# Scratch buffer and ordering of the adjacency value check on the Scalar engine

A Trainium2 kernel in raw Bass, reviewed for correctness before it was run.

## The reference

~~~python
import numpy as np
import jax
import jax.numpy as jnp
def _softmax(x, axis=-1):
    return jax.nn.softmax(x, axis=axis)
def _gelu(x):
    return jax.nn.gelu(x, approximate=True)
def _silu(x):
    return jax.nn.silu(x)
def _sigmoid(x):
    return jax.nn.sigmoid(x)
def _layernorm(x, axis=-1, eps=1e-05):
    m = jnp.mean(x, axis=axis, keepdims=True)
    v = jnp.var(x, axis=axis, keepdims=True)
    return (x - m) / jnp.sqrt(v + eps)
def _scatter_add(tgt, idx, src, axis=0):
    return tgt.at[idx].add(src)
def _segment_sum(src, seg, n):
    return jax.ops.segment_sum(src, seg, n)
kernel_name = 'mk_adj_resnorm_d1_adj_r2_bf5a75'
def setup_inputs(seed: int=0):
    np.random.seed(seed)
    _w = jnp.asarray
    def _rec_inputs():
        import jax
        import jax.numpy as jnp
        _gk = jax.random.key(seed)
        x = -0.0002928 + 1 * jax.random.normal(jax.random.fold_in(_gk, 1), (8, 1024, 128), jnp.float32)
        _a = jax.random.bernoulli(jax.random.fold_in(_gk, 2), 0.0078125, (8, 1024, 1024))
        _a = jnp.logical_or(_a, jnp.swapaxes(_a, -1, -2))
        _a = jnp.logical_or(_a, jnp.eye(1024, dtype=bool))
        adj = _a.astype(jnp.int32)
        return (x, adj)
    x, adj = _rec_inputs()
    def _L0_gnn_setup():
        import jax, jax.numpy as jnp
        import numpy as np
        B, N, D_IN, D_OUT, R = (8, 1024, 128, 128, 4)
        key = jax.random.key(seed)
        k1, k2, k3, k4 = jax.random.split(key, 4)
        x = jax.random.normal(k1, (B, N, D_IN), dtype=jnp.float32)
        adj = jnp.zeros((1,), dtype=jnp.float32)
        relation = jax.random.randint(k2, (B, N, N), 0, R + 1, dtype=jnp.int32)
        weight = jax.random.normal(k3, (R, D_IN, D_OUT), dtype=jnp.float32) * 0.05
        bias = jax.random.normal(k4, (D_OUT,), dtype=jnp.float32) * 0.05
        return {'x': x, 'adj': adj, 'relation': relation, 'weight': weight, 'bias': bias}
    _L0_gnn_all = _L0_gnn_setup()
    _L0_gnn_in = {k: v for k, v in _L0_gnn_all.items() if k in ('adj', 'weight', 'bias')}
    del _L0_gnn_all
    return {'x': x, 'adj': adj, 'L0_gnn_adj': _L0_gnn_in['adj'], 'L0_gnn_weight': _L0_gnn_in['weight'], 'L0_gnn_bias': _L0_gnn_in['bias']}
def reference(x, adj, L0_gnn_adj, L0_gnn_weight, L0_gnn_bias):
    import jax
    import jax.numpy as jnp
    def _L0_gnn_ref(x, adj, relation, weight, bias):
        import jax, jax.numpy as jnp
        import numpy as np
        B, N, D_IN, D_OUT, R = (8, 1024, 128, 128, 4)
        rel_ids = jnp.arange(1, weight.shape[0] + 1, dtype=relation.dtype)
        masks = (relation[None] == rel_ids[:, None, None, None]).astype(x.dtype)
        h = jnp.einsum('rbnm,bmd->rbnd', masks, x)
        y = jnp.einsum('rbnd,rdo->bno', h, weight)
        return y + bias
    x = _layernorm(x + _L0_gnn_ref(x, L0_gnn_adj, adj, L0_gnn_weight, L0_gnn_bias), axis=-1)
    return x
_drawn_inputs = setup_inputs
def setup_inputs(seed=0):
    import zlib
    import numpy as np
    out = dict(_drawn_inputs(seed))
    spreads = {}
    factors = {'L0_gnn_bias': 2.706}
    for name, (base, spread) in spreads.items():
        noise = np.random.default_rng([zlib.crc32(name.encode()), seed]).standard_normal(out[name].shape)
        drawn = base * np.exp(spread * noise) if base else spread * noise
        out[name] = jnp.asarray(drawn.astype(out[name].dtype))
    for name, factor in factors.items():
        out[name] = (out[name] * factor).astype(out[name].dtype)
    return out
~~~

## The kernel before

This version failed with a data race:

~~~text
RaceCondition: Single-core race (core 0)
WRITE(junk) without proper synchronization with prior op WRITE(junk) which is Activation instruction #2, but this WRITE is only synchronized with Activation instructions through #0.
Prior Instruction I-282 : ACT Activation wait:S[adj_loaded00]>=16 out=[dt.bfloat16@junk_set:[[2048, 128], [1, 2048]], dt.float32@squares_set:[[32, 128], [1, 1]]] in=[dt.int32@adj_sb_set:[[24576, 128], [1, 2048]], dt.float32@minus_set:[[1, 128], [1, 1]], 2, 0] func=ActivationFunctionType.Square  update:S[pairs_checked]++1
Current Instruction I-284 : ACT Activation wait:S[adj_loaded01]>=16 out=[dt.bfloat16@junk_set:[[2048, 128], [1, 2048]], dt.float32@squares_set+1:[[32, 128], [1, 1]]] in=[dt.int32@adj_sb_set+2048:[[24576, 128], [1, 2048]], dt.float32@minus_set:[[1, 128], [1, 1]], 2, 0] func=ActivationFunctionType.Square  update:S[pairs_checked]++1
~~~

~~~python
from contextlib import ExitStack
import concourse.bass as bass
from concourse import mybir
P = 128
FP32 = mybir.dt.float32
BF16 = mybir.dt.bfloat16
FP16 = mybir.dt.float16
INT32 = mybir.dt.int32
UINT16 = mybir.dt.uint16
ALU = mybir.AluOpType
ACT = mybir.ActivationFunctionType
AX = mybir.AxisListType
EPS = 1e-5
TOP = 14
SPAN = 2.0 ** 14
LEAST = 2.0 ** -100
EXPONENT = 0x7F800000
class Group:
    def __init__(self, b, first, count, index, place):
        self.b, self.first, self.count, self.index, self.place = b, first, count, index, place
        self.bank = index % 2
        self.units = range(first, first + count)
        self.us = slice(first, first + count)
        self.cols = slice(first * P, (first + count) * P)
class Rows:
    def __init__(self, b, first, count, index):
        self.b, self.first, self.count, self.index = b, first, count, index
        self.units = range(first, first + count)
        self.us = slice(first, first + count)
def adj_resnorm_kernel(nc, x, adj, weight, bias, out):
    B, N, D = x.shape
    R = weight.shape[0]
    J = N // P
    S = 8
    K = J // S
    PAIRS = J // 2
    GU = 4
    T_BANKS = 4
    ADJ_SLOTS = 3
    X_SLOTS = 4
    assert J == 8 and R > 1 and B >= 4 and D == P and S % 2 == 0
    x_d = x.rearrange("b (k p s) d -> b p k s d", p=P, s=S)
    adj_d = adj.rearrange("b (k p s) m -> b p k s m", p=P, s=S)
    out_d = out.rearrange("b (k p s) d -> b p k s d", p=P, s=S)
    def rows_of(view, b, first, count):
        k, s = divmod(first, S)
        if count >= S:
            return view[b, :, k:k + count // S, :, :]
        return view[b, :, k, s:s + count, :]
    def units_of(tile, first, count):
        part = tile[:, first:first + count, :]
        return part.rearrange("p (k s) d -> p k s d", s=S) if count >= S else part
    groups = []
    for b in range(B):
        for place, (first, count) in enumerate([(0, 4), (4, 4)] if b < B - 1 else [(0, 4), (4, 2), (6, 2)]):
            groups.append(Group(b, first, count, len(groups), place))
    sets = [Rows(b, 0, J, b) for b in range(B - 1)] + [Rows(B - 1, 0, 4, B - 1), Rows(B - 1, 4, 4, B)]
    STEADY = 2 * (B - 1)
    def last_group_of(b):
        return 2 * b + 1 if b < B - 1 else 2 * b + 2
    def group_of(b, u):
        return 2 * b + u // GU
    def unit_no(b, u):
        return J * b + u
    def pair_no(b, k):
        return PAIRS * b + k
    ctx = ExitStack()
    with ctx:
        def sb(name, shape, dt):
            return ctx.enter_context(nc.sbuf_tensor(name, shape, dt))
        def pb(name, shape, dt):
            return ctx.enter_context(nc.psum_tensor(name, shape, dt))
        def sem(name):
            return ctx.enter_context(nc.semaphore(name))
        ident = sb("ident", [P, P], BF16)
        ones = sb("ones", [P, 1], FP32)
        minus = sb("minus", [P, 1], FP32)
        eps = sb("eps", [P, 1], FP32)
        bias_sb = sb("bias_sb", [P, D], FP32)
        w_sb = sb("w_sb", [P, R, D], FP32)
        adj_sb = sb("adj_sb", [P, ADJ_SLOTS, J, N], INT32)
        junk = sb("junk", [P, 2, N], BF16)
        mask_t = sb("mask_t", [P, 2, J, N], BF16)
        x_sb = sb("x_sb", [P, X_SLOTS, J, D], FP32)
        x_up = sb("x_up", [P, J, D], FP32)
        x_hi = sb("x_hi", [P, 2, J, D], FP16)
        x_lo = sb("x_lo", [P, 2, J, D], FP16)
        row_max = sb("row_max", [P, B, J], FP32)
        largest = sb("largest", [P, B], FP32)
        power = sb("power", [P, 1], FP32)
        down = sb("down", [P, B], FP32)
        up = sb("up", [P, B], FP32)
        h_all = sb("h_all", [P, R, GU * P], FP32)
        rows = sb("rows", [P, 2, J, D], FP32)
        stats = sb("stats", [P, J, 6], FP32)
        gap = sb("gap", [P, J], FP32)
        within = sb("within", [P, J], FP32)
        mean2 = sb("mean2", [P, J], FP32)
        spread = sb("spread", [P, J], FP32)
        std = sb("std", [P, J], FP32)
        guess = sb("guess", [P, J], FP32)
        square = sb("square", [P, J], FP32)
        half = sb("half", [P, J], FP32)
        rstd = sb("rstd", [P, 2, J], FP32)
        shift = sb("shift", [P, 2, J], FP32)
        squares = sb("squares", [P, B * PAIRS], FP32)
        far = sb("far", [P, B, J], FP32)
        odd = sb("odd", [P, 2], FP32)
        worst = sb("worst", [P, 1], FP32)
        found = sb("found", [P, 1], FP32)
        again = sb("again", [1, 1], INT32)
        ids_t = [pb(f"ids_t{n}", [P, J, P], BF16) for n in range(T_BANKS)]
        h_ps = [pb(f"h_ps{n}", [P, GU * P], FP32) for n in range(2)]
        y_ps = [pb(f"y_ps{n}", [P, GU, D], FP32) for n in range(2)]
        low = adj_sb.bitcast(BF16) if hasattr(adj_sb, "bitcast") else adj_sb[:, :, :, :].bitcast(BF16)
        s_w = sem("weights_loaded")
        s_bias = sem("bias_loaded")
        s_x = [sem(f"x_loaded{n}") for n in range(X_SLOTS)]
        s_adj = [[sem(f"adj_loaded{slot}{k}") for k in range(PAIRS)] for slot in range(ADJ_SLOTS)]
        s_out = [sem(f"rows_stored{side}") for side in range(2)]
        s_last = sem("last_rows_stored")
        s_zero = sem("ident_zeroed")
        s_ident = sem("ident_ready")
        s_const = sem("constants_ready")
        s_tr = sem("units_transposed")
        s_mask = sem("units_masked")
        s_check = sem("pairs_checked")
        s_scale = sem("batches_scaled")
        s_up = sem("x_scaled")
        s_hi = sem("hi_ready")
        s_lo = sem("lo_ready")
        s_xb = sem("xb_ready")
        s_prod = sem("groups_multiplied")
        s_h = sem("h_copied")
        s_y = sem("groups_projected")
        s_sum = sem("groups_summed")
        s_var = sem("variances_ready")
        s_std = sem("std_ready")
        s_rstd = sem("rstd_ready")
        s_half = sem("rows_times_rstd")
        s_norm = sem("rows_normalised")
        s_aside = sem("last_rows_normalised_by_act")
        s_done = sem("last_rows_normalised_by_dve")
        s_found = sem("found_ready")
        s_count = sem("count_ready")
        s_again = sem("again_ready")
        first_pass = ExitStack()
        block = first_pass.enter_context(nc.Block())
        @block.sync
        def _(sp):
            def load_x(b):
                slot = b % X_SLOTS
                if b >= X_SLOTS:
                    sp.wait_ge(s_sum, last_group_of(b - X_SLOTS) + 1)
                sp.dma_start(units_of(x_sb[:, slot], 0, J), rows_of(x_d, b, 0, J)).then_inc(s_x[slot], 16)
            def load_adj(b, k):
                slot = b % ADJ_SLOTS
                if b >= ADJ_SLOTS:
                    sp.wait_ge(s_tr, unit_no(b - ADJ_SLOTS, 2 * k + 1) + 1)
                    sp.wait_ge(s_check, pair_no(b - ADJ_SLOTS, k) + 1)
                sp.dma_start(adj_sb[:, slot, 2 * k:2 * k + 2, :], rows_of(adj_d, b, 2 * k, 2)).then_inc(s_adj[slot][k], 16)
            def store(r, signal):
                sp.dma_start(rows_of(out_d, r.b, r.first, r.count),
                             units_of(rows[:, r.b % 2], r.first, r.count)).then_inc(signal, 16)
            load_x(0)
            load_adj(0, 0)
            sp.dma_start(w_sb[:, 0, :], weight[0]).then_inc(s_w, 16)
            sp.dma_start(bias_sb[:, :], bias.rearrange("(a d) -> a d", a=1).to_broadcast([P, D])).then_inc(s_bias, 16)
            load_adj(0, 1)
            load_x(1)
            load_adj(0, 2)
            load_adj(0, 3)
            for k in range(PAIRS):
                load_adj(1, k)
            load_x(2)
            for k in range(PAIRS):
                load_adj(2, k)
            load_x(3)
            for b in range(B - 1):
                if b + 3 < B:
                    load_adj(b + 3, 0)
                    load_adj(b + 3, 1)
                if b >= 2:
                    sp.wait_ge(s_norm, b - 2 + 1)
                    store(sets[b - 2], s_out[b % 2])
                if b + 3 < B:
                    load_adj(b + 3, 2)
                    load_adj(b + 3, 3)
                if b >= 1 and b + 3 < B:
                    load_x(b + 3)
            for r in sets[B - 3:]:
                sp.wait_ge(s_norm, r.index + 1)
                if r.index == B - 1:
                    sp.wait_ge(s_aside, 1)
                if r.index == B:
                    sp.wait_ge(s_aside, 2)
                    sp.wait_ge(s_done, 1)
                store(r, s_last)
            for side in range(2):
                sp.wait_ge(s_out[side], 16 * len([b for b in range(B - 3) if b % 2 == side]))
            sp.wait_ge(s_last, 16 * len(sets[B - 3:]))
        @block.gpsimd
        def _(pool):
            nc.gpsimd.memset(ident[:, :], 0.0).then_inc(s_zero, 1)
            pool.wait_ge(s_zero, 1)
            nc.gpsimd.affine_select(out=ident[:, :], in_=ident[:, :], compare_op=ALU.not_equal, fill=1.0,
                                    base=0, pattern=[[-1, P]], channel_multiplier=1).then_inc(s_ident, 1)
            def scale_x(b):
                pool.wait_ge(s_scale, b + 1)
                if b >= 1:
                    pool.wait_ge(s_lo, b)
                nc.gpsimd.tensor_tensor(x_up[:, :], x_sb[:, b % X_SLOTS],
                                        up[:, b:b + 1].unsqueeze(2).to_broadcast([P, J, D]),
                                        ALU.mult).then_inc(s_up, 1)
            def split_lo(b):
                pool.wait_ge(s_up, b + 1)
                pool.wait_ge(s_hi, b + 1)
                if b >= 2:
                    pool.wait_ge(s_prod, last_group_of(b - 2) + 1)
                nc.gpsimd.tensor_tensor(x_lo[:, b % 2], x_up[:, :], x_hi[:, b % 2],
                                        ALU.subtract).then_inc(s_lo, 1)
            def add_bias(b):
                pool.wait_ge(s_lo, b + 1)
                nc.gpsimd.tensor_tensor(x_sb[:, b % X_SLOTS], x_sb[:, b % X_SLOTS],
                                        bias_sb[:, :].unsqueeze(1).to_broadcast([P, J, D]),
                                        ALU.add).then_inc(s_xb, 1)
            def normalise(r, count):
                pool.wait_ge(s_rstd, r.index + 1)
                us = slice(r.first, r.first + count)
                part = rows[:, r.b % 2, us, :]
                wide = [P, count, D]
                nc.gpsimd.tensor_tensor(part, part, rstd[:, r.b % 2, us].unsqueeze(2).to_broadcast(wide),
                                        ALU.mult).then_inc(s_half, 1)
                pool.wait_ge(s_half, r.index + 1)
                nc.gpsimd.tensor_tensor(part, part, shift[:, r.b % 2, us].unsqueeze(2).to_broadcast(wide),
                                        ALU.add).then_inc(s_norm, 1)
            scale_x(0)
            split_lo(0)
            pool.wait_ge(s_bias, 16)
            add_bias(0)
            for b in range(B):
                if b + 1 < B:
                    scale_x(b + 1)
                    split_lo(b + 1)
                    add_bias(b + 1)
                if b >= 1:
                    normalise(sets[b - 1], J)
            normalise(sets[B - 1], 2)
            normalise(sets[B], 1)
        @block.scalar
        def _(act):
            def check(b, k):
                slot = b % ADJ_SLOTS
                act.wait_ge(s_adj[slot][k], 16 * (b // ADJ_SLOTS + 1))
                at = pair_no(b, k)
                nc.scalar.activation(junk[:, :, :], adj_sb[:, slot, 2 * k:2 * k + 2, :], ACT.Square,
                                     scale=2.0, bias=minus[:, 0:1],
                                     accum_out=squares[:, at:at + 1]).then_inc(s_check, 1)
            def split_hi(b):
                act.wait_ge(s_scale, b + 1)
                if b >= 2:
                    act.wait_ge(s_prod, last_group_of(b - 2) + 1)
                nc.scalar.activation(x_hi[:, b % 2], x_sb[:, b % X_SLOTS], ACT.Copy,
                                     scale=up[:, b:b + 1]).then_inc(s_hi, 1)
            def copy_h(g):
                act.wait_ge(s_prod, g.index + 1)
                nc.scalar.activation(h_all[:, g.bank, 0:g.count * P], h_ps[g.bank][:, 0:g.count * P], ACT.Copy).then_inc(s_h, 1)
            def root(r):
                act.wait_ge(s_var, r.index + 1)
                nc.scalar.activation(std[:, r.us], spread[:, r.us], ACT.Sqrt, bias=eps[:, 0:1]).then_inc(s_std, 1)
            def normalise(r, units):
                act.wait_ge(s_rstd, r.index + 1)
                for u in units:
                    last = nc.scalar.activation(rows[:, r.b % 2, u, :], rows[:, r.b % 2, u, :], ACT.Identity,
                                                bias=shift[:, r.b % 2, u:u + 1], scale=rstd[:, r.b % 2, u:u + 1])
                last.then_inc(s_aside, 1)
            act.preload_act_table(ACT.Sqrt)
            act.wait_ge(s_const, 1)
            split_hi(0)
            check(0, 0)
            check(0, 1)
            for g in groups[:STEADY]:
                b = g.b
                if g.index >= 1:
                    copy_h(groups[g.index - 1])
                if g.place == 1 and b >= 1:
                    root(sets[b - 1])
                if g.place == 0:
                    split_hi(b + 1)
                    check(b, 2)
                    check(b, 3)
                else:
                    check(b + 1, 0)
                    check(b + 1, 1)
            last, a, c, d = groups[STEADY - 1:]
            copy_h(last)
            check(a.b, 2)
            check(a.b, 3)
            root(sets[B - 2])
            for g in (a, c, d):
                copy_h(g)
            for r in sets[B - 1:]:
                root(r)
            normalise(sets[B - 1], sets[B - 1].units[2:])
            normalise(sets[B], sets[B].units[1:3])
        @block.tensor
        def _(pe):
            def transpose_unit(b, u):
                slot = b % ADJ_SLOTS
                if u % 2 == 0:
                    pe.wait_ge(s_adj[slot][u // 2], 16 * (b // ADJ_SLOTS + 1))
                bank = ids_t[u % T_BANKS]
                if unit_no(b, u) >= T_BANKS:
                    pe.wait_ge(s_mask, unit_no(b, u) - T_BANKS + 1)
                words = adj_sb[:, slot, u, :].bitcast(BF16).rearrange("p (k q s t) -> p k s t q", k=K, q=P, s=S, t=2)
                for j in range(J):
                    last = nc.tensor.transpose(bank[:, j, :], words[:, j // S, j % S, 0, :], ident[:, :])
                last.then_inc(s_tr, 1)
            def products(g, n, of):
                todo = [(j, part) for part in (x_hi, x_lo) for j in range(J)]
                lo, hi = len(todo) * n // of, len(todo) * (n + 1) // of
                if n == 0:
                    pe.wait_ge(s_mask, unit_no(g.b, g.units[-1]) + 1)
                    pe.wait_ge(s_hi, g.b + 1)
                    if g.index >= 2:
                        pe.wait_ge(s_h, g.index - 1)
                if lo <= J < hi:
                    pe.wait_ge(s_lo, g.b + 1)
                for j, part in todo[lo:hi]:
                    last = nc.tensor.matmul(h_ps[g.bank][:, 0:g.count * P], part[:, g.b % 2, j, :],
                                            mask_t[:, g.b % 2, j, g.cols], start=(j == 0 and part is x_hi),
                                            stop=(j == J - 1 and part is x_lo))
                if hi == len(todo):
                    last.then_inc(s_prod, 1)
            def project(g):
                pe.wait_ge(s_h, g.index + 1)
                if g.index >= 2:
                    pe.wait_ge(s_sum, g.index - 1)
                for n in range(g.count):
                    last = nc.tensor.matmul(y_ps[g.bank][:, n, :], h_all[:, g.bank, n * P:(n + 1) * P], w_sb[:, 0, :],
                                            start=True, stop=True)
                last.then_inc(s_y, 1)
            pe.wait_ge(s_ident, 1)
            for u in range(GU):
                transpose_unit(0, u)
            pe.wait_ge(s_w, 16)
            for g in groups[:STEADY + 1]:
                b = g.b
                coming = [(b, GU + n) if g.place == 0 else (b + 1, n) for n in range(GU)]
                products(g, 0, GU)
                transpose_unit(*coming[0])
                products(g, 1, GU)
                transpose_unit(*coming[1])
                if g.index >= 1:
                    project(groups[g.index - 1])
                transpose_unit(*coming[2])
                products(g, 2, GU)
                transpose_unit(*coming[3])
                products(g, 3, GU)
            a, c, d = groups[STEADY:]
            products(c, 0, 1)
            project(a)
            products(d, 0, 1)
            project(c)
            project(d)
            pe.wait_ge(s_found, 1)
            nc.tensor.matmul(ids_t[0][0:1, 0, 0:2].bitcast(FP32), found[:, :], ones[:, :],
                             start=True, stop=True).then_inc(s_count, 1)
        @block.vector
        def _(dve):
            s_rm, s_mx, s_pw, s_dn = (sem(n) for n in ("row_max_ready", "largest_ready", "power_ready", "down_ready"))
            s_far, s_far2, s_odd = (sem(n) for n in ("far_ready", "far_nonzero", "odd_ready"))
            s_st = sem("stats_ready")
            s_gap, s_gap2, s_within = (sem(n) for n in ("gap_ready", "gap_squared", "within_ready"))
            s_worst = sem("worst_ready")
            s_n = [sem(f"root{n}") for n in range(4)]
            def scale_maxima(b):
                slot = b % X_SLOTS
                dve.wait_ge(s_x[slot], 16 * (b // X_SLOTS + 1))
                nc.vector.tensor_reduce(row_max[:, b, :], x_sb[:, slot], AX.X, ALU.max,
                                        apply_absolute_value=True).then_inc(s_rm, 1)
            def scale_largest(b):
                dve.wait_ge(s_rm, b + 1)
                nc.vector.tensor_reduce(largest[:, b:b + 1], row_max[:, b, :], AX.X, ALU.max).then_inc(s_mx, 1)
            def scale_power(b):
                dve.wait_ge(s_mx, b + 1)
                nc.vector.tensor_scalar(power[:, :].bitcast(INT32), largest[:, b:b + 1].bitcast(INT32), EXPONENT, None,
                                        ALU.bitwise_and).then_inc(s_pw, 1)
            def scale_down(b):
                dve.wait_ge(s_pw, b + 1)
                nc.vector.tensor_scalar(down[:, b:b + 1], power[:, :], LEAST, 2.0 ** -TOP, ALU.max, ALU.mult).then_inc(s_dn, 1)
            def scale_up(b):
                dve.wait_ge(s_dn, b + 1)
                nc.vector.reciprocal(up[:, b:b + 1], down[:, b:b + 1]).then_inc(s_scale, 1)
            def mask_unit(b, u):
                dve.wait_ge(s_tr, unit_no(b, u) + 1)
                if b >= 2:
                    dve.wait_ge(s_prod, group_of(b - 2, u) + 1)
                nc.vector.tensor_scalar(mask_t[:, b % 2, :, u * P:(u + 1) * P], ids_t[u % T_BANKS][:, :, :].bitcast(UINT16),
                                        down[:, b:b + 1], None, ALU.mult).then_inc(s_mask, 1)
            def sum_rows(g):
                dve.wait_ge(s_y, g.index + 1)
                dve.wait_ge(s_xb, g.b + 1)
                if g.b >= 2 and g.place == 0:
                    dve.wait_ge(s_out[g.b % 2], 16 * (g.b // 2))
                nc.vector.tensor_tensor(rows[:, g.b % 2, g.us, :], y_ps[g.bank][:, 0:g.count, :], x_sb[:, g.b % X_SLOTS, g.us, :],
                                        ALU.add).then_inc(s_sum, 1)
            def statistics(g):
                dve.wait_ge(s_sum, g.index + 1)
                for u in g.units:
                    last = nc.vector.bn_stats(stats[:, u, :], rows[:, g.b % 2, u, :])
                last.then_inc(s_st, 1)
            def combine(r, g):
                dve.wait_ge(s_st, g.index + 1)
                even, odd_ = stats[:, r.us, 0:3], stats[:, r.us, 3:6]
                nc.vector.tensor_tensor(gap[:, r.us], even[:, :, 1], odd_[:, :, 1], ALU.subtract).then_inc(s_gap, 1)
                nc.vector.tensor_tensor(mean2[:, r.us], even[:, :, 1], odd_[:, :, 1], ALU.add)
                nc.vector.tensor_tensor(within[:, r.us], even[:, :, 2], odd_[:, :, 2], ALU.add).then_inc(s_within, 1)
                dve.wait_ge(s_gap, r.index + 1)
                nc.vector.tensor_tensor(gap[:, r.us], gap[:, r.us], gap[:, r.us], ALU.mult).then_inc(s_gap2, 1)
            def variances(r):
                dve.wait_ge(s_gap2, r.index + 1)
                dve.wait_ge(s_within, r.index + 1)
                nc.vector.scalar_tensor_tensor(out=spread[:, r.us], in0=gap[:, r.us], scalar=D / 4.0, in1=within[:, r.us],
                                               op0=ALU.mult, op1=ALU.add).then_inc(s_var, 1)
            def invert(r):
                dve.wait_ge(s_std, r.index + 1)
                nc.vector.reciprocal(guess[:, r.us], std[:, r.us]).then_inc(s_n[0], 1)
            def other_root(r):
                dve.wait_ge(s_n[0], r.index + 1)
                nc.vector.scalar_tensor_tensor(out=square[:, r.us], in0=spread[:, r.us], scalar=D * EPS,
                                               in1=guess[:, r.us], op0=ALU.add, op1=ALU.mult).then_inc(s_n[1], 1)
            def add_roots(r):
                dve.wait_ge(s_n[1], r.index + 1)
                nc.vector.tensor_tensor(square[:, r.us], square[:, r.us], std[:, r.us], ALU.add).then_inc(s_n[2], 1)
            def invert_sum(r):
                dve.wait_ge(s_n[2], r.index + 1)
                nc.vector.reciprocal(half[:, r.us], square[:, r.us]).then_inc(s_n[3], 1)
            def scale_and_shift(r):
                dve.wait_ge(s_n[3], r.index + 1)
                side = r.b % 2
                nc.vector.tensor_scalar(rstd[:, side, r.us], half[:, r.us], 2 * D ** 0.5, None, ALU.mult)
                nc.vector.scalar_tensor_tensor(out=shift[:, side, r.us], in0=mean2[:, r.us], scalar=-D ** 0.5,
                                               in1=half[:, r.us], op0=ALU.mult, op1=ALU.mult).then_inc(s_rstd, 1)
            def normalise(r, units):
                dve.wait_ge(s_rstd, r.index + 1)
                for u in units:
                    last = nc.vector.tensor_scalar(rows[:, r.b % 2, u, :], rows[:, r.b % 2, u, :],
                                                   rstd[:, r.b % 2, u:u + 1], shift[:, r.b % 2, u:u + 1],
                                                   ALU.mult, ALU.add)
                last.then_inc(s_done, 1)
            def find():
                dve.wait_ge(s_check, B * PAIRS)
                nc.vector.tensor_reduce(odd[:, 0:1], squares[:, :], AX.X, ALU.max)
                nc.vector.scalar_tensor_tensor(out=far[:, :, :], in0=row_max[:, :, :], scalar=SPAN,
                                               in1=largest[:, :].unsqueeze(2).to_broadcast([P, B, J]),
                                               op0=ALU.mult, op1=ALU.is_lt).then_inc(s_far, 1)
                dve.wait_ge(s_far, 1)
                nc.vector.scalar_tensor_tensor(out=far[:, :, :], in0=row_max[:, :, :], scalar=0.0, in1=far[:, :, :],
                                               op0=ALU.is_gt, op1=ALU.mult).then_inc(s_far2, 1)
                dve.wait_ge(s_far2, 1)
                nc.vector.tensor_reduce(odd[:, 1:2], far[:, :, :], AX.XY, ALU.max).then_inc(s_odd, 1)
                dve.wait_ge(s_odd, 1)
                nc.vector.scalar_tensor_tensor(out=worst[:, :], in0=odd[:, 0:1], scalar=2.0 * N + 4.0, in1=odd[:, 1:2],
                                               op0=ALU.is_gt, op1=ALU.max).then_inc(s_worst, 1)
                dve.wait_ge(s_worst, 1)
                nc.vector.tensor_scalar(found[:, :], worst[:, :], 0.0, None, ALU.is_gt).then_inc(s_found, 1)
            nc.vector.memset(eps[:, :], D * EPS)
            nc.vector.memset(ones[:, :], 1.0)
            nc.vector.memset(minus[:, :], -1.0).then_inc(s_const, 1)
            for part in (scale_maxima, scale_largest, scale_power, scale_down, scale_up):
                part(0)
            for u in range(GU):
                mask_unit(0, u)
            for g in groups[:STEADY]:
                b = g.b
                before = groups[g.index - 1] if g.index >= 1 else None
                if g.place == 0:
                    scale_maxima(b + 1)
                    mask_unit(b, GU)
                    scale_largest(b + 1)
                    scale_power(b + 1)
                    scale_down(b + 1)
                    mask_unit(b, GU + 1)
                    scale_up(b + 1)
                    mask_unit(b, GU + 2)
                    if before:
                        sum_rows(before)
                    mask_unit(b, GU + 3)
                    if before:
                        statistics(before)
                        combine(sets[b - 1], before)
                        variances(sets[b - 1])
                else:
                    r = sets[b - 1] if b >= 1 else None
                    mask_unit(b + 1, 0)
                    if r:
                        invert(r)
                        other_root(r)
                    mask_unit(b + 1, 1)
                    if r:
                        add_roots(r)
                        invert_sum(r)
                    mask_unit(b + 1, 2)
                    if r:
                        scale_and_shift(r)
                    sum_rows(before)
                    mask_unit(b + 1, 3)
                    statistics(before)
            last, a, c, d = groups[STEADY - 1:]
            r, ra, rb = sets[B - 2:]
            mask_unit(a.b, GU)
            mask_unit(a.b, GU + 1)
            sum_rows(last)
            mask_unit(a.b, GU + 2)
            mask_unit(a.b, GU + 3)
            statistics(last)
            combine(r, last)
            variances(r)
            find()
            invert(r)
            other_root(r)
            add_roots(r)
            invert_sum(r)
            scale_and_shift(r)
            sum_rows(a)
            statistics(a)
            combine(ra, a)
            variances(ra)
            sum_rows(c)
            invert(ra)
            other_root(ra)
            statistics(c)
            add_roots(ra)
            invert_sum(ra)
            sum_rows(d)
            scale_and_shift(ra)
            statistics(d)
            combine(rb, d)
            variances(rb)
            invert(rb)
            other_root(rb)
            add_roots(rb)
            invert_sum(rb)
            scale_and_shift(rb)
            normalise(rb, rb.units[3:])
            dve.wait_ge(s_count, 1)
            nc.vector.tensor_copy(again[:, :], ids_t[0][0:1, 0, 0:2].bitcast(FP32)).then_inc(s_again, 1)
        first_pass.close()
        g_w = sem("g_weights_loaded")
        g_x = sem("g_x_loaded")
        g_adj = [sem(f"g_adj_loaded{n}") for n in range(PAIRS)]
        g_out, g_batch = sem("g_rows_stored"), sem("g_batches_stored")
        g_hi, g_rest, g_mid, g_lo, g_xb = (sem(f"g_{n}_ready") for n in ("hi", "rest", "mid", "lo", "xb"))
        g_cast, g_tr, g_mask = sem("g_units_cast"), sem("g_units_transposed"), sem("g_units_masked")
        g_prod, g_h, g_y = sem("g_products_done"), sem("g_h_copied"), sem("g_projected")
        g_sum, g_stats, g_gap, g_var = sem("g_summed"), sem("g_stats"), sem("g_gap"), sem("g_var")
        g_std, g_norm = sem("g_std"), sem("g_normalised")
        g_root = [sem(f"g_root{n}") for n in range(5)]
        g_gap2 = sem("g_gap_squared")
        NG = 2
        ids = adj_sb[:, 1, 0:4, :].bitcast(BF16).rearrange("p a (c j q) -> p (a c) j q", j=J, q=P)
        xb = adj_sb[:, 2, 0:2, :].bitcast(FP32).rearrange("p t (j d) -> p t j d", d=D)
        parts = [x_hi[:, 0].bitcast(BF16), x_hi[:, 1].bitcast(BF16), x_lo[:, 0].bitcast(BF16)]
        rest = xb[:, 1]
        masks = mask_t[:, 0]
        def halves(t, n):
            return t[..., n * GU * P:(n + 1) * GU * P]
        def second_pass():
            with nc.Block() as block:
                @block.sync
                def _(sp):
                    sp.dma_start(w_sb[:, 1:R, :], weight[1:R].rearrange("r d o -> d r o")).then_inc(g_w, 16)
                    with sp.Fori(0, B) as b:
                        sp.dma_start(units_of(x_sb[:, 0], 0, J), x_d[b]).then_inc(g_x, 16)
                        for k in range(PAIRS):
                            sp.dma_start(adj_sb[:, 0, 2 * k:2 * k + 2, :], rows_of(adj_d, b, 2 * k, 2)).then_inc(g_adj[k], 16)
                        for g in range(NG):
                            sp.wait_ge(g_norm, NG * b + g + 1)
                            sp.dma_start(rows_of(out_d, b, g * GU, GU), units_of(rows[:, 0], g * GU, GU)).then_inc(g_out, 16)
                        sp.wait_ge(g_out, 16 * NG * (b + 1))
                        sp.sem_inc(g_batch, 1)
                @block.gpsimd
                def _(pool):
                    with pool.Fori(0, B) as b:
                        pool.wait_ge(g_x, 16 * (b + 1))
                        nc.gpsimd.tensor_tensor(xb[:, 0], x_sb[:, 0],
                                                bias_sb[:, :].unsqueeze(1).to_broadcast([P, J, D]),
                                                ALU.add).then_inc(g_xb, 1)
                @block.scalar
                def _(act):
                    with act.Fori(0, B) as b:
                        for u in range(J):
                            act.wait_ge(g_adj[u // 2], 16 * (b + 1))
                            nc.scalar.activation(ids[:, u].rearrange("p (k s) q -> p k s q", s=S),
                                                 adj_sb[:, 0, u, :].rearrange("p (k q s) -> p k s q", q=P, s=S),
                                                 ACT.Relu).then_inc(g_cast, 1)
                        act.wait_ge(g_x, 16 * (b + 1))
                        nc.scalar.activation(parts[0], x_sb[:, 0], ACT.Copy).then_inc(g_hi, 1)
                        for g in range(NG):
                            for r in range(R):
                                done = R * (NG * b + g) + r
                                act.wait_ge(g_prod, done + 1)
                                nc.scalar.activation(h_all[:, r, :], h_ps[r % 2][:, :], ACT.Copy).then_inc(g_h, 1)
                            act.wait_ge(g_var, NG * b + g + 1)
                            us = slice(g * GU, (g + 1) * GU)
                            nc.scalar.activation(std[:, us], spread[:, us], ACT.Sqrt,
                                                 bias=eps[:, 0:1]).then_inc(g_std, 1)
                @block.tensor
                def _(pe):
                    pe.wait_ge(g_w, 16)
                    with pe.Fori(0, B) as b:
                        for g in range(NG):
                            for n in range(GU):
                                pe.wait_ge(g_cast, J * b + GU * g + n + 1)
                                if g:
                                    pe.wait_ge(g_mask, R * GU * (NG * b + g))
                                for j in range(J):
                                    last = nc.tensor.transpose(ids_t[n][:, j, :], ids[:, g * GU + n, j, :], ident[:, :])
                                last.then_inc(g_tr, 1)
                            pe.wait_ge(g_hi, b + 1)
                            pe.wait_ge(g_lo, b + 1)
                            for r in range(R):
                                done = R * (NG * b + g) + r
                                pe.wait_ge(g_mask, GU * (done + 1))
                                if r >= 2:
                                    pe.wait_ge(g_h, done - 1)
                                for j in range(J):
                                    for n, part in enumerate(parts):
                                        last = nc.tensor.matmul(
                                            h_ps[r % 2][:, :], part[:, j, :], halves(masks[:, j, :], r % 2),
                                            start=(j == 0 and n == 0), stop=(j == J - 1 and n == len(parts) - 1))
                                last.then_inc(g_prod, 1)
                            pe.wait_ge(g_h, R * (NG * b + g + 1))
                            for n in range(GU):
                                for r in range(R):
                                    last = nc.tensor.matmul(y_ps[0][:, n, :], h_all[:, r, n * P:(n + 1) * P],
                                                            w_sb[:, r, :], start=(r == 0), stop=(r == R - 1))
                            last.then_inc(g_y, 1)
                @block.vector
                def _(dve):
                    with dve.Fori(0, B) as b:
                        dve.wait_ge(g_hi, b + 1)
                        nc.vector.tensor_tensor(rest, x_sb[:, 0], parts[0], ALU.subtract).then_inc(g_rest, 1)
                        dve.wait_ge(g_rest, b + 1)
                        nc.vector.tensor_copy(parts[1], rest).then_inc(g_mid, 1)
                        dve.wait_ge(g_mid, b + 1)
                        nc.vector.tensor_tensor(parts[2], rest, parts[1], ALU.subtract).then_inc(g_lo, 1)
                        for g in range(NG):
                            us = slice(g * GU, (g + 1) * GU)
                            for r in range(R):
                                if r >= 2:
                                    dve.wait_ge(g_prod, R * (NG * b + g) + r - 1)
                                for n in range(GU):
                                    dve.wait_ge(g_tr, J * b + GU * g + n + 1)
                                    at = (r % 2 * GU + n) * P
                                    nc.vector.tensor_scalar(masks[:, :, at:at + P], ids_t[n][:, :, :], float(r + 1),
                                                            None, ALU.is_equal).then_inc(g_mask, 1)
                            dve.wait_ge(g_xb, b + 1)
                            dve.wait_ge(g_y, NG * b + g + 1)
                            nc.vector.tensor_tensor(rows[:, 0, us, :], y_ps[0][:, :, :], xb[:, 0, us, :], ALU.add).then_inc(g_sum, 1)
                            dve.wait_ge(g_sum, NG * b + g + 1)
                            for u in range(g * GU, (g + 1) * GU):
                                last = nc.vector.bn_stats(stats[:, u, :], rows[:, 0, u, :])
                            last.then_inc(g_stats, 1)
                            dve.wait_ge(g_stats, NG * b + g + 1)
                            even, odd = stats[:, us, 0:3], stats[:, us, 3:6]
                            nc.vector.tensor_tensor(gap[:, us], even[:, :, 1], odd[:, :, 1], ALU.subtract)
                            nc.vector.tensor_tensor(mean2[:, us], even[:, :, 1], odd[:, :, 1], ALU.add)
                            nc.vector.tensor_tensor(within[:, us], even[:, :, 2], odd[:, :, 2], ALU.add).then_inc(g_gap, 1)
                            dve.wait_ge(g_gap, NG * b + g + 1)
                            nc.vector.tensor_tensor(gap[:, us], gap[:, us], gap[:, us], ALU.mult).then_inc(g_gap2, 1)
                            dve.wait_ge(g_gap2, NG * b + g + 1)
                            nc.vector.scalar_tensor_tensor(out=spread[:, us], in0=gap[:, us], scalar=D / 4.0,
                                                           in1=within[:, us], op0=ALU.mult, op1=ALU.add).then_inc(g_var, 1)
                            dve.wait_ge(g_std, NG * b + g + 1)
                            nc.vector.reciprocal(guess[:, us], std[:, us]).then_inc(g_root[0], 1)
                            dve.wait_ge(g_root[0], NG * b + g + 1)
                            nc.vector.scalar_tensor_tensor(out=square[:, us], in0=spread[:, us], scalar=D * EPS,
                                                           in1=guess[:, us], op0=ALU.add, op1=ALU.mult).then_inc(g_root[1], 1)
                            dve.wait_ge(g_root[1], NG * b + g + 1)
                            nc.vector.tensor_tensor(square[:, us], square[:, us], std[:, us], ALU.add).then_inc(g_root[2], 1)
                            dve.wait_ge(g_root[2], NG * b + g + 1)
                            nc.vector.reciprocal(half[:, us], square[:, us]).then_inc(g_root[3], 1)
                            dve.wait_ge(g_root[3], NG * b + g + 1)
                            nc.vector.tensor_scalar(rstd[:, 0, us], half[:, us], 2 * D ** 0.5, None, ALU.mult)
                            nc.vector.scalar_tensor_tensor(out=shift[:, 0, us], in0=mean2[:, us], scalar=-D ** 0.5,
                                                           in1=half[:, us], op0=ALU.mult, op1=ALU.mult).then_inc(g_root[4], 1)
                            dve.wait_ge(g_root[4], NG * b + g + 1)
                            for u in range(g * GU, (g + 1) * GU):
                                last = nc.vector.tensor_scalar(rows[:, 0, u, :], rows[:, 0, u, :], rstd[:, 0, u:u + 1],
                                                               shift[:, 0, u:u + 1], ALU.mult, ALU.add)
                            last.then_inc(g_norm, 1)
        high = nc.values_load(again[0:1, 0:1], min_val=0, max_val=P)
        with nc.If(high > 0):
            second_pass()
def kernel(x, adj, L0_gnn_adj, L0_gnn_weight, L0_gnn_bias):
    import numpy as np
    import concourse.bacc as bacc
    from concourse.bass_utils import run_bass_kernel_spmd
    nc = bacc.Bacc("TRN2", target_bir_lowering=False, num_devices=1)
    arrays = {"x": np.ascontiguousarray(x), "adj": np.ascontiguousarray(adj),
              "weight": np.ascontiguousarray(L0_gnn_weight), "bias": np.ascontiguousarray(L0_gnn_bias)}
    args = [nc.dram_tensor(name, a.shape, mybir.dt.from_np(a.dtype), kind="ExternalInput").ap()
            for name, a in arrays.items()]
    out = nc.dram_tensor("out", arrays["x"].shape, FP32, kind="ExternalOutput").ap()
    adj_resnorm_kernel(nc, *args, out)
    return run_bass_kernel_spmd(nc, [arrays], core_ids=[0]).results[0]["out"]
~~~

## The change

The Scalar engine squares 2a−1 over each pair of adjacency units and accumulates the sum in `squares`; the full-size result is thrown away into `junk`. The change gives `junk` two halves, picks one with `at % 2`, and has each check wait on `s_check` until the check that last used that half has finished. This orders the throwaway writes while two checks can still be in flight. An unused bitcast, `low`, is removed.

~~~diff
--- before.py
+++ after.py
@@ -78,9 +78,9 @@
         eps = sb("eps", [P, 1], FP32)
         bias_sb = sb("bias_sb", [P, D], FP32)
         w_sb = sb("w_sb", [P, R, D], FP32)
         adj_sb = sb("adj_sb", [P, ADJ_SLOTS, J, N], INT32)
-        junk = sb("junk", [P, 2, N], BF16)
+        junk = sb("junk", [P, 2, 2, N], BF16)
         mask_t = sb("mask_t", [P, 2, J, N], BF16)
         x_sb = sb("x_sb", [P, X_SLOTS, J, D], FP32)
         x_up = sb("x_up", [P, J, D], FP32)
         x_hi = sb("x_hi", [P, 2, J, D], FP16)
@@ -111,9 +111,8 @@
         again = sb("again", [1, 1], INT32)
         ids_t = [pb(f"ids_t{n}", [P, J, P], BF16) for n in range(T_BANKS)]
         h_ps = [pb(f"h_ps{n}", [P, GU * P], FP32) for n in range(2)]
         y_ps = [pb(f"y_ps{n}", [P, GU, D], FP32) for n in range(2)]
-        low = adj_sb.bitcast(BF16) if hasattr(adj_sb, "bitcast") else adj_sb[:, :, :, :].bitcast(BF16)
         s_w = sem("weights_loaded")
         s_bias = sem("bias_loaded")
         s_x = [sem(f"x_loaded{n}") for n in range(X_SLOTS)]
         s_adj = [[sem(f"adj_loaded{slot}{k}") for k in range(PAIRS)] for slot in range(ADJ_SLOTS)]
@@ -252,9 +251,11 @@
             def check(b, k):
                 slot = b % ADJ_SLOTS
                 act.wait_ge(s_adj[slot][k], 16 * (b // ADJ_SLOTS + 1))
                 at = pair_no(b, k)
-                nc.scalar.activation(junk[:, :, :], adj_sb[:, slot, 2 * k:2 * k + 2, :], ACT.Square,
+                if at >= 2:
+                    act.wait_ge(s_check, at - 1)
+                nc.scalar.activation(junk[:, at % 2], adj_sb[:, slot, 2 * k:2 * k + 2, :], ACT.Square,
                                      scale=2.0, bias=minus[:, 0:1],
                                      accum_out=squares[:, at:at + 1]).then_inc(s_check, 1)
             def split_hi(b):
                 act.wait_ge(s_scale, b + 1)
~~~

## The check

The check is the build for the chip, then a run in the instruction-level simulator with its race detector on. The run must end, and the outputs must be finite and agree with the reference within bounds. The ways it can end:

A. it passes
B. a data race: two accesses to the same memory (SBUF, PSUM or DRAM) that nothing orders, a PSUM bank conflict among them
C. a semaphore race: a wait that different increments can meet, or an increment or clear that is not ordered with a wait and can change what the wait sees
D. deadlock or hang: instructions wait on each other for ever, whether the build finds the cycle, the simulator stops, or the run times out
E. NaN or inf turns up in an output or on the way
F. wrong values: finite, but they differ from the reference by more than the check allows
G. a read of memory that was never written or still holds another tile's data, or an access out of bounds
H. the build refuses the kernel: no space, an operand or instruction that the hardware rules do not allow, or a check of the builder such as low-precision accumulation
I. the chip stops the program with an error

## The review, before the run

**The edited code.** `check` runs on ACT in the order `at` = 0..31. `act.wait_ge(s_check, at - 1)` means that checks 0..at−2 have completed, and `at-2` is the last writer of `junk[:, at % 2]`. The wait only looks back on its own engine, so it cannot block. `junk[:, at % 2]` is [P, 2, N], the same shape as the input. `squares` columns are distinct. The earlier race is closed.

**Space.** `junk` grows to 8 KiB per partition. The total is about 188.5 kB (`adj_sb` 96 KiB, `mask_t` 32 KiB, `x_sb` 16 KiB), which fits in the roughly 208 KiB the Trainium skill's SBUF page gives as usable. PSUM is 4 + 2 + 2 = 8 banks.

**Orderings checked and found safe:**
- `adj_sb` reload waits on both `s_tr` and `s_check`.
- `x_hi` and `x_lo` reuse waits on `s_prod` of batch b−2.
- `x_up` is guarded by `s_lo`. The in-place `add_bias` follows `split_lo`, which followed `s_hi`.
- `x_sb` reload waits on `s_sum`.
- `ids_t` reuse waits on `s_mask`, `h_ps` on `s_h`, and `y_ps` on `s_sum`.
- `h_all` bank: `s_prod` of group g comes after `project(g-2)` on the in-order PE.
- `mask_t` waits on `s_prod` of `group_of(b - 2, u)`.
- `gap`, `spread`, `guess` and `square` are covered by the `s_std` and `s_n` chain. `mean2` and `half` are covered because `statistics` waits on a `s_sum` issued after `scale_and_shift`.
- `rstd` and `shift` per side are covered through the store wait in `sum_rows`.

**Layout and numerics.** Column m = 8q + j matches the row order of `x_sb`. `down` is a power of two, so `mask_t` is exact in bf16. x·`up` stays below 2^15, inside fp16. For 0/1 adjacency each pair sums to 2N, below the threshold 2N + 4.

**Least trusted: the store semaphores against `sum_rows`.** The wait before `rows` is reused is:

`if g.b >= 2 and g.place == 0: dve.wait_ge(s_out[g.b % 2], 16 * (g.b // 2))`

The increments come from `for b in range(B - 1)` with `if b >= 2: store(sets[b - 2], s_out[b % 2])`. With B = 8 that is b = 2..6:
- `s_out[0]` gets `sets[0]`, `sets[2]`, `sets[4]`, and ends at 48.
- `s_out[1]` gets `sets[1]`, `sets[3]`, and ends at 32.

`for r in sets[B - 3:]` stores `sets[5]` to `sets[8]` with `store(r, s_last)`, so `sets[5]` never reaches `s_out[1]`. SP's own final wait agrees: for side 1 it counts `range(B - 3)` and expects 32.

The waits by batch:
- b=2: 16, and b=3: 16. Met.
- b=4: 32, and b=5: 32. Met.
- b=6: 48 on side 0. Met.
- b=7: 48 on side 1, where only 32 ever arrives. Not met.

The b=7 wait is executed. `groups[14]` is (b=7, first 0, place 0), bound to `a` in `last, a, c, d = groups[STEADY - 1:]`, and the tail calls `sum_rows(a)`. The memory itself would be safe after `sets[5]` is stored, but the wait names a semaphore that this store does not raise.

**Consequence.** DVE stops at `sum_rows(a)`, with `s_sum` at 14 and `s_rstd` at 7. PE stops in `project(d)` on `s_sum >= 15`. ACT stops in `root` of `sets[7]` on `s_var >= 8`. Pool stops in `normalise(sets[7], 2)` on `s_rstd >= 8`. SP stores `sets[5]` and `sets[6]`, then waits for `s_norm >= 8`. No engine can move.

The previous run stopped at the second check of batch 0, so it never got this far. Nothing in the edit touches these counts. Tracing groups 0..13 found no earlier cycle and no unordered pair that would be reported first. `find()` precedes the stuck call, and its wait for 32 checks is met.

A 3%, B 5%, C 1%, D 87%, E 1%, F 1%, G 1%, H 1%, I 0%.

Forecast: D.

## The result

The version deadlocked.

~~~text
DeadlockException: Deadlock detected!
simulate(): machine quiescent with 36 timeline(s) still parked — deadlock:
  core 0 I-1493: parked on DeviceAcquire { device: Engine { engine: PE, component: WAIT_STAGE }, role: OTHER, parts: DeviceParts { mask: 65535, mode: 0 } }
  core 0 I-1493: parked on SemWait { wait: SyncWait { sync_type: semaphore, id: 135, ant_name: Some("groups_summed"), wait_mode: sem_ge_imm, wait_value: Some(15), wait_reg: None }, receive_overhead_ns: 29 }
  core 0 I-1494: parked on DeviceAcquire { device: Engine { engine: PE, component: WAIT_STAGE }, role: OTHER, parts: DeviceParts { mask: 65535, mode: 0 } }
  core 0 I-1496: parked on DeviceAcquire { device: Engine { engine: PE, component: WAIT_STAGE }, role: OTHER, parts: DeviceParts { mask: 65535, mode: 0 } }
  core 0 I-153: parked on SemWait { wait: SyncWait { sync_type: semaphore, id: 140, ant_name: Some("rows_normalised"), wait_mode: sem_ge_imm, wait_value: Some(8), wait_reg: None }, receive_overhead_ns: 0 }
  core 0 I-2029: parked on SemWait { wait: SyncWait { sync_type: semaphore, id: 119, ant_name: Some("rows_stored1"), wait_mode: sem_ge_imm, wait_value: Some(48), wait_reg: None }, receive_overhead_ns: 7 }
  core 0 I-2031: parked on DeviceAcquire { device: Engine { engine: DVE, component: WAIT_STAGE }, role: OTHER, parts: DeviceParts { mask: 65535, mode: 0 } }
  core 0 I-2032: parked on DeviceAcquire { device: Engine { engine: DVE, component: WAIT_STAGE }, role: OTHER, parts: DeviceParts { mask: 65535, mode: 0 } }
  core 0 I-2033: parked on DeviceAcquire { device: Engine { engine: DVE, component: WAIT_STAGE }, role: OTHER, parts: DeviceParts { mask: 65535, mode: 0 } }
  core 0 I-2034: parked on DeviceAcquire { device: Engine { engine: DVE, component: WAIT_STAGE }, role: OTHER, parts: DeviceParts { mask: 65535, mode: 0 } }
  core 0 I-2036: parked on DeviceAcquire { device: Engine { engine: DVE, component: WAIT_STAGE }, role: OTHER, parts: DeviceParts { mask: 65535, mode: 0 } }
  core 0 I-2037: parked on DeviceAcquire { device: Engine { engine: DVE, component: WAIT_STAGE }, role: OTHER, parts: DeviceParts { mask: 65535, mode: 0 } }
  core 0 I-2038: parked on DeviceAcquire { device: Engine { engine: DVE, component: WAIT_STAGE }, role: OTHER, parts: DeviceParts { mask: 65535, mode: 0 } }
  core 0 I-2040: parked on DeviceAcquire { device: Engine { engine: DVE, component: WAIT_STAGE }, role: OTHER, parts: DeviceParts { mask: 65535, mode: 0 } }
  core 0 I-2092: parked on DeviceAcquire { device: Engine { engine: Pool, component: WAIT_STAGE }, role: OTHER, parts: DeviceParts { mask: 65535, mode: 0 } }
[cut]
~~~

## The repair

A later version passed the same check. Against the failing version:

~~~diff
--- before.py
+++ after.py
@@ -194,10 +194,10 @@
                 if r.index == B:
                     sp.wait_ge(s_aside, 2)
                     sp.wait_ge(s_done, 1)
-                store(r, s_last)
+                store(r, s_last if r.index > B - 3 else s_out[r.b % 2])
             for side in range(2):
-                sp.wait_ge(s_out[side], 16 * len([b for b in range(B - 3) if b % 2 == side]))
-            sp.wait_ge(s_last, 16 * len(sets[B - 3:]))
+                sp.wait_ge(s_out[side], 16 * len([b for b in range(B - 2) if b % 2 == side]))
+            sp.wait_ge(s_last, 16 * len(sets[B - 2:]))
         @block.gpsimd
         def _(pool):
             nc.gpsimd.memset(ident[:, :], 0.0).then_inc(s_zero, 1)
~~~

## Why

**The lines.** Vector reuses a half of `rows` only after the earlier store from that half:

`dve.wait_ge(s_out[g.b % 2], 16 * (g.b // 2))`

It is executed for `g.b >= 2 and g.place == 0`. For b = 7 it asks side 1 for 16 · 3 = 48, which means the stores of batches 1, 3 and 5.

SP raises `s_out` only in its main loop, through `store(sets[b - 2], s_out[b % 2])` under `if b >= 2`. With B = 8, b runs over 2..6, so `sets[0]` to `sets[4]` are stored there. Side 0 receives 3 · 16 = 48 and side 1 receives 2 · 16 = 32.

`sets[5]` is stored in the tail loop `for r in sets[B - 3:]`, where every store is `store(r, s_last)`. Batch 5 is therefore written out, but `rows_stored1` stays at 32. The other stores of that tail also raise `s_last`, so no later instruction of the first pass could bring 48.

**The message.** I-2029 is parked on `rows_stored1` with value 48. SP's own final wait on side 1 counts `range(B - 3)` and asks for 32, so the wait for 48 can only be Vector's for b = 7, place 0. That is `sum_rows(a)`, group 14.

Code order on each side of the hang:
- SP stores `sets[5]` and `sets[6]`, then waits for `s_norm` at `r.index + 1` = 8 before it stores `sets[7]`. This is I-153, `rows_normalised` 8.
- Vector finishes `scale_and_shift(r)` for `sets[6]`, then stops in `sum_rows(a)`. Groups 0..13 are summed, so `groups_summed` is 14.
- PE runs `project(a)` and `project(c)`, which need 13 and 14, then stops in `project(d)`, which needs 15. This is I-1493.

PE waits for Vector. SP waits for Pool's normalise of `sets[7]`, which needs Vector's `s_rstd`. Vector waits for an increment that no one issues. Its wait is unsatisfiable by itself, and the others pile up behind it.

**The edited lines.** They are not involved. `find()` stands before `sum_rows(a)` in Vector's order and waits for all 32 checks. All 32 checks therefore completed with no race reported, and the two halves of `junk` with the `s_check` wait did their work. The earlier run stopped at the second check of batch 0 and never reached this place.

**The repair.** `store(r, s_last if r.index > B - 3 else s_out[r.b % 2])` sends the store of `sets[5]` to `s_out[1]`, which then reaches 48. This is a cure: Vector now waits for the store that last read the half it is about to overwrite.

The other two lines keep SP's closing totals in step. `s_last` now carries the three stores of `sets[6]` to `sets[8]`, so 48 is right; the old 64 would have left SP waiting for ever (not run). `range(B - 2)` makes the closing wait on side 1 cover the moved store as well.

Lowering Vector's wait to 32 would end the hang but leave the overwrite unordered against the store of `sets[5]` (not run).

**Not settled.** The message is cut. The ACT wait and the semaphore on which Pool stands are not printed; they follow only from the code.

## On a chip

It would hang on a chip too, because the code issues only 32 increments on `rows_stored1` and Vector waits for 48. The Trainium skill's "Debugging Trainium Hangs" page lists an unsatisfiable semaphore wait among the causes of a kernel-level hang; no chip run is shown.

## The review in hindsight

The forecast was right, and it named the stuck instruction. The deciding step was to list, per side, which stores raise `s_out` ("`s_out[1]` gets `sets[1]`, `sets[3]`, and ends at 32") and set that beside the wait of each batch, up to "b=7: 48 on side 1, where only 32 ever arrives."

The review did not take SP's closing wait as proof that the counts agree. That wait uses `range(B - 3)` and matches SP's own stores, so reading SP alone shows nothing wrong. The disagreement appears only against Vector's formula `16 * (g.b // 2)`.

It also checked that the b = 7 wait is really executed, by binding `a` to group 14 with place 0. Its predictions of `s_sum >= 15` for PE and `s_norm >= 8` for SP are the values in the message. Its predicted waits for ACT and Pool cannot be checked against the printed part. The message shows no flaw in the argument.

## What to carry to other kernels

When a kernel stores its last batches in a separate tail with another semaphore, list the increments of each semaphore over loop and tail, and compare them with every waiter on every engine. A closing wait on the storing engine can match its own stores while a wait elsewhere still counts a store that was moved to another semaphore. After a fix to an early failure, trace the unchanged code behind it to the end, since the earlier run never reached it.
